# Attention edge loop: the row addition moved into PSUM accumulation, the ReLU fused on the Vector engine, the row weighting split between Vector and GpSimd, and the pipeline shortened by one step

A Trainium2 kernel in raw Bass, reviewed for correctness before it was run.

## The reference

~~~python
import numpy as np
import jax
import jax.numpy as jnp
def _softmax(x, axis=-1):
    return jax.nn.softmax(x, axis=axis)
def _gelu(x):
    return jax.nn.gelu(x, approximate=True)
def _silu(x):
    return jax.nn.silu(x)
def _sigmoid(x):
    return jax.nn.sigmoid(x)
def _layernorm(x, axis=-1, eps=1e-05):
    m = jnp.mean(x, axis=axis, keepdims=True)
    v = jnp.var(x, axis=axis, keepdims=True)
    return (x - m) / jnp.sqrt(v + eps)
def _scatter_add(tgt, idx, src, axis=0):
    return tgt.at[idx].add(src)
def _segment_sum(src, seg, n):
    return jax.ops.segment_sum(src, seg, n)
kernel_name = 'mk_gnn_resnorm_d2_gnn_r32_97d25c'
def setup_inputs(seed: int=0):
    np.random.seed(seed)
    _w = jnp.asarray
    def _rec_inputs():
        import jax
        import jax.numpy as jnp
        _gk = jax.random.key(seed)
        x = -0.0002117 + 1 * jax.random.normal(jax.random.fold_in(_gk, 1), (3125, 256), jnp.float32)
        src = jax.random.randint(jax.random.fold_in(_gk, 2), (50000,), 0, 3125, jnp.int32)
        dst = jax.random.randint(jax.random.fold_in(_gk, 3), (50000,), 0, 3125, jnp.int32)
        _o = jnp.argsort(dst, stable=True)
        src = src[_o]
        dst = dst[_o]
        edge_weight = jax.random.uniform(jax.random.fold_in(_gk, 13), (50000,), jnp.float32, 0.0, 1)
        return (x, src, dst, edge_weight)
    x, src, dst, edge_weight = _rec_inputs()
    def _L0_gnn_setup():
        import jax, jax.numpy as jnp
        import numpy as np
        N = 3125
        E = 100000
        F_IN = 256
        F_OUT = 256
        key = jax.random.key(seed)
        k1, k2, k3, k4, k5 = jax.random.split(key, 5)
        x = jax.random.normal(k1, (N, F_IN), dtype=jnp.float32)
        edge_row = jax.random.randint(k2, (E,), 0, N, dtype=jnp.int32)
        edge_col = jax.random.randint(k3, (E,), 0, N, dtype=jnp.int32)
        edge_val = jax.random.uniform(k4, (E,), dtype=jnp.float32)
        W = jax.random.normal(k5, (2 * F_IN, F_OUT), dtype=jnp.float32) * (1.0 / np.sqrt(2 * F_IN))
        b = jnp.zeros((F_OUT,), dtype=jnp.float32)
        return {'x': x, 'edge_row': edge_row, 'edge_col': edge_col, 'edge_val': edge_val, 'W': W, 'b': b}
    _L0_gnn_all = _L0_gnn_setup()
    _L0_gnn_in = {k: v for k, v in _L0_gnn_all.items() if k in ('W', 'b')}
    del _L0_gnn_all
    def _L1_gnn_setup():
        import jax, jax.numpy as jnp
        import numpy as np
        N = 50000
        D = 256
        H = 8
        C = D // H
        E = 12500
        NEG_SLOPE = 0.2
        def _gatv2_layer(x, src, dst, Wl, Wr, att, b):
            n = x.shape[0]
            xl = (x @ Wl).reshape(n, H, C)
            xr = (x @ Wr).reshape(n, H, C)
            e = jax.nn.leaky_relu(xl[src] + xr[dst], NEG_SLOPE)
            score = jnp.einsum('ehc,hc->eh', e, att)
            smax = jax.ops.segment_max(score, dst, num_segments=n)
            ex = jnp.exp(score - smax[dst])
            denom = jax.ops.segment_sum(ex, dst, num_segments=n)
            alpha = ex / jnp.maximum(denom[dst], 1e-16)
            out = jax.ops.segment_sum(alpha[:, :, None] * xl[src], dst, num_segments=n)
            return out.reshape(n, H * C) + b
        key = jax.random.key(seed)
        ks = jax.random.split(key, 12)
        inp = {'edge_index': jax.random.randint(ks[0], (2, E), 0, N, dtype=jnp.int64) if jax.config.jax_enable_x64 else jax.random.randint(ks[0], (2, E), 0, N), 'node_embedding': jax.random.normal(ks[1], (N, D), jnp.float32) * 0.1}
        for i in range(2):
            inp[f'Wl{i}'] = jax.random.normal(ks[2 + 4 * i], (D, D), jnp.float32) / np.sqrt(D).astype(np.float32)
            inp[f'Wr{i}'] = jax.random.normal(ks[3 + 4 * i], (D, D), jnp.float32) / np.sqrt(D).astype(np.float32)
            inp[f'att{i}'] = jax.random.normal(ks[4 + 4 * i], (H, C), jnp.float32) / np.sqrt(C).astype(np.float32)
            inp[f'b{i}'] = jnp.zeros((D,), jnp.float32)
        return inp
    _L1_gnn_all = _L1_gnn_setup()
    _L1_gnn_in = {k: v for k, v in _L1_gnn_all.items() if k in ('Wl0', 'Wr0', 'att0', 'b0', 'Wl1', 'Wr1', 'att1', 'b1')}
    del _L1_gnn_all
    return {'x': x, 'src': src, 'dst': dst, 'edge_weight': edge_weight, 'L0_gnn_W': _L0_gnn_in['W'], 'L0_gnn_b': _L0_gnn_in['b'], 'L1_gnn_Wl0': _L1_gnn_in['Wl0'], 'L1_gnn_Wr0': _L1_gnn_in['Wr0'], 'L1_gnn_att0': _L1_gnn_in['att0'], 'L1_gnn_b0': _L1_gnn_in['b0'], 'L1_gnn_Wl1': _L1_gnn_in['Wl1'], 'L1_gnn_Wr1': _L1_gnn_in['Wr1'], 'L1_gnn_att1': _L1_gnn_in['att1'], 'L1_gnn_b1': _L1_gnn_in['b1']}
def reference(x, src, dst, edge_weight, L0_gnn_W, L0_gnn_b, L1_gnn_Wl0, L1_gnn_Wr0, L1_gnn_att0, L1_gnn_b0, L1_gnn_Wl1, L1_gnn_Wr1, L1_gnn_att1, L1_gnn_b1):
    import jax
    import jax.numpy as jnp
    def _L0_gnn_ref(x, edge_row, edge_col, edge_val, W, b):
        import jax, jax.numpy as jnp
        import numpy as np
        N = 3125
        E = 100000
        F_IN = 256
        F_OUT = 256
        gathered = edge_val[:, None] * x[edge_col]
        support = jax.ops.segment_sum(gathered, edge_row, num_segments=N)
        h = jnp.concatenate([x, support], axis=1)
        out = h @ W + b
        return jax.nn.relu(out)
    def _L1_gnn_ref(edge_index, node_embedding, Wl0, Wr0, att0, b0, Wl1, Wr1, att1, b1):
        import jax, jax.numpy as jnp
        import numpy as np
        N = 50000
        D = 256
        H = 8
        C = D // H
        E = 12500
        NEG_SLOPE = 0.2
        def _gatv2_layer(x, src, dst, Wl, Wr, att, b):
            n = x.shape[0]
            xl = (x @ Wl).reshape(n, H, C)
            xr = (x @ Wr).reshape(n, H, C)
            e = jax.nn.leaky_relu(xl[src] + xr[dst], NEG_SLOPE)
            score = jnp.einsum('ehc,hc->eh', e, att)
            smax = jax.ops.segment_max(score, dst, num_segments=n)
            ex = jnp.exp(score - smax[dst])
            denom = jax.ops.segment_sum(ex, dst, num_segments=n)
            alpha = ex / jnp.maximum(denom[dst], 1e-16)
            out = jax.ops.segment_sum(alpha[:, :, None] * xl[src], dst, num_segments=n)
            return out.reshape(n, H * C) + b
        n = node_embedding.shape[0]
        loops = jnp.arange(n, dtype=edge_index.dtype)
        src = jnp.concatenate([edge_index[0], loops])
        dst = jnp.concatenate([edge_index[1], loops])
        x = node_embedding
        for Wl, Wr, att, b in ((Wl0, Wr0, att0, b0), (Wl1, Wr1, att1, b1)):
            tmp = _gatv2_layer(x, src, dst, Wl, Wr, att, b)
            x = x + jax.nn.gelu(tmp, approximate=False)
        return x
    edge_index = jnp.stack([src, dst])
    x = _layernorm(x + _L0_gnn_ref(x, src, dst, edge_weight, L0_gnn_W, L0_gnn_b), axis=-1)
    x = _layernorm(x + _L1_gnn_ref(edge_index, x, L1_gnn_Wl0, L1_gnn_Wr0, L1_gnn_att0, L1_gnn_b0, L1_gnn_Wl1, L1_gnn_Wr1, L1_gnn_att1, L1_gnn_b1), axis=-1)
    return x
_drawn_inputs = setup_inputs
def setup_inputs(seed=0):
    import zlib
    import numpy as np
    out = dict(_drawn_inputs(seed))
    spreads = {'L0_gnn_b': (0.0, 0.1), 'L1_gnn_b0': (0.0, 0.1), 'L1_gnn_b1': (0.0, 0.304)}
    factors = {}
    for name, (base, spread) in spreads.items():
        noise = np.random.default_rng([zlib.crc32(name.encode()), seed]).standard_normal(out[name].shape)
        drawn = base * np.exp(spread * noise) if base else spread * noise
        out[name] = jnp.asarray(drawn.astype(out[name].dtype))
    for name, factor in factors.items():
        out[name] = (out[name] * factor).astype(out[name].dtype)
    return out
~~~

## The kernel before

This version passed the check below.

Parts that the change does not touch are left out, as marked.

~~~python
import concourse.bass as bass
from concourse import mybir
from contextlib import ExitStack
FP32 = mybir.dt.float32
BF16 = mybir.dt.bfloat16
I32 = mybir.dt.int32
ALU = mybir.AluOpType
ACT = mybir.ActivationFunctionType
AX = mybir.AxisListType.X
P = 128
N, D, H, E = 3125, 256, 8, 50000
C = D // H
NT = -(-N // P)
NP = NT * P
TAIL = N - (NT - 1) * P
NB = -(-E // P)
EB = NB + 1
EP = EB * P
G = 4
PAIRS = (NB + 2 * NT - 1) // 2
NI = -(-2 * PAIRS // G) * G
NG = NI // G
IR = NI // G
K = P // H
WG = K // G
NW = -(-NI // K)
RING = 3 * WG
LAG = 2 * WG - 1
LINE = H * (K + 1) + P
NJ = NT - 1
VS = EB // G + NJ
XW = D + H
RW = D + 2 * H
UW = D + 1
BIG = 1.0e30
NO_EDGE_DST = float(NP + 800)
NOWHERE = 5000.0
SKIP = 60000.0
PIECES = 5
SLOPE = 0.2
EPS = 1e-5
LAST_EDGES = E - (P - 1) * EB
# ... lines 43 to 49 left out
def build(nc, x, src, dst, edge_weight, W0, b0, gat, out):
    top = ExitStack()
    def sb(name, shape, dt):
        return top.enter_context(nc.sbuf_tensor(name, shape, dt))
    def dram(name, shape, dt):
        return nc.dram_tensor(name, shape, dt)
# ... lines 56 to 65 left out
    def stage():
# ... lines 67 to 74 left out
        def sem(name):
            sems.append(nc.alloc_semaphore(name=f"s{k}_{name}"))
            return sems[-1]
        ps = lambda name, shape: ctx.enter_context(nc.psum_tensor(f"p{k}_{name}", shape, FP32))
        return ctx, sem, ps
    with top:
# ... lines 81 to 98 left out
        X = sb("X", [P, NT * D], FP32)
        Xv = X[:, :].rearrange("p (t d) -> p t d", d=D)
        gath = sb("gath", [P, RING * G * RW], FP32)
        ROWS = gath[:, :].rearrange("p (i w) -> p i w", w=RW)
        node = sb("node", [P, NT * (RW + D)], FP32)
        ACC = node[:, 0:NT * RW].rearrange("p (t w) -> p t w", t=NT)
        TARGET = node[:, NT * RW:].rearrange("p (t w) -> p t w", t=NT)
        SUP = node[:, 0:NT * D].rearrange("p (t d) -> p t d", t=NT)
        WGT = node[:, NT * RW:NT * RW + NI]
        POSI = node[:, NT * RW + NI:NT * RW + 2 * NI].bitcast(I32)
        NLOC = sb("NLOC", [P, NI], FP32)
        END = sb("END", [P, NI], FP32)
        SRCI = sb("SRCI", [P, NI], I32)
        JROW = sb("JROW", [1, P], I32)
        JP = sb("JP", [1, NI // 2], I32)
        FIRST = sb("FIRST", [P, P], FP32)
        RST = sb("RST", [P, NW, P + 1], FP32)
        OWN = sb("OWN", [P, NT, H], FP32)
        LBC = sb("LBC", [P, 4, G * P], BF16)
        OHT = sb("OHT", [P, 2, G * P], FP32)
        OH = sb("OH", [P, 2, G, P], FP32)
        work = sb("work", [P, 2 * G * D + 2 * G * (D + H)], FP32)
        Z = work[:, 0:2 * G * D].rearrange("p (s w) -> p s w", s=2)
        T = work[:, 2 * G * D:].rearrange("p (s w) -> p s w", s=2)
        ctx, sem, ps = stage()
        with ctx:
            M = node[:, 0:NT * EB]
            CUM = gath[:, 0:NT * EB]
# ... lines 127 to 129 left out
            WL = tmp_w[:, 2 * EB:3 * EB]
            SF = tmp_w[:, 3 * EB:4 * EB]
            DF = tmp_w[:, 4 * EB:5 * EB]
            PV = tmp_w[:, 5 * EB:6 * EB]
            BK = tmp_w[:, 6 * EB:7 * EB]
            POS = tmp_w[:, 7 * EB:8 * EB]
            JUNK = tmp_w[:, 8 * EB:9 * EB]
            NX = tmp_w[:, 9 * EB:10 * EB]
            RESET = tmp_w[:, 0:NI]
            small = ctx.enter_context(nc.sbuf_tensor("prep_small", [P, 640], FP32))
            before = ctx.enter_context(nc.sbuf_tensor("before", [P, P], FP32))
            PC = small[:, 0:1].bitcast(I32)
            NC = small[:, 1:2].bitcast(I32)
            RT = small[:, 8:8 + NT]
            CD = small[:, 40:40 + NT + NJ]
            OFF = small[:, 96:96 + NT]
            BI = small[:, 128:128 + NJ].bitcast(I32)
            BI2 = small[:, 160:160 + NJ].bitcast(I32)
            FB = small[:, 192:192 + NJ]
            SLOTS = small[:, 224:224 + NJ]
            HALFI = small[:, 256:256 + NJ].bitcast(I32)
            HALF2 = small[:, 288:288 + NJ].bitcast(I32)
            S2 = small[:, 320:320 + NJ]
            OFS = small[:, 352:352 + NJ]
            DOF = small[:, 384:384 + NJ]
            VB = small[:, 416:416 + NJ]
            VBI = small[:, 448:448 + NJ].bitcast(I32)
            VBJ = small[:, 480:480 + NJ].bitcast(I32)
            JC = small[:, 512:512 + G + 1]
            JI = small[:, 520:520 + G + 1].bitcast(I32)
            BIX = small[:, 528:528 + G].bitcast(I32)
            BF = small[:, 536:536 + G]
            J128 = small[:, 544:544 + G]
            LE = small[:, 552:552 + G]
            PAST = JUNK[:, 0:G * NJ].rearrange("p (g j) -> p g j", g=G)
# ... lines 165 to 167 left out
            LB16 = ctx.enter_context(nc.sbuf_tensor("loc16", [P, G, P], BF16))
            TI = FIRST[:, :].bitcast(I32)
# ... lines 170 to 179 left out
            with nc.Block() as block:
                @block.sync
                def _(sp):
# ... lines 183 to 187 left out
                    sp.dma_start(PC[1:P, :], dst[0:(P - 1) * EB].rearrange("(p c) -> p c", c=EB)[:, EB - 1:EB],
                                 allow_slow_non_contiguous=True).then_inc(loaded, 16)
                    sp.dma_start(NC[0:P - 2, :], dst[EB:(P - 1) * EB].rearrange("(p c) -> p c", c=EB)[:, 0:1],
                                 allow_slow_non_contiguous=True).then_inc(loaded, 16)
                    sp.dma_start(NC[P - 2:P - 1, :], dst[(P - 1) * EB:(P - 1) * EB + 1].rearrange("(a c) -> a c", a=1)).then_inc(loaded, 16)
                    sp.dma_start(Xv[:, 0:NT - 1, :], x[0:(NT - 1) * P, :].rearrange("(t p) d -> p t d", p=P)).then_inc(x_loaded, 16)
# ... lines 194 to 202 left out
                    sp.dma_start(step_d[0, 0:NI].rearrange("(g p) -> p g", p=IR), JI[0:IR, 0:G],
                                 allow_slow_non_contiguous=True).then_inc(steps_stored, 16)
                    sp.dma_start(step_d[0, NI:].rearrange("(p a) -> p a", a=1), JI[:, G:G + 1],
                                 allow_slow_non_contiguous=True).then_inc(steps_stored, 16)
                    sp.wait_ge(steps_stored, 32)
                    sp.dma_start(JROW[0:1, :], step_d[:, NI:]).then_inc(steps_back, 16)
                    sp.dma_start(JP[0:1, :], step_d[:, 0:NI].rearrange("a (c two) -> a c two", two=2)[:, :, 0],
                                 allow_slow_non_contiguous=True).then_inc(steps_back, 16)
                    sp.dma_start(TI, step_d[:, NI:].broadcast_to([P, P])).then_inc(steps_back, 16)
                    sp.wait_ge(rows_ready, 1)
                    sp.dma_start(loc_d[:, :].rearrange("(g p) q -> p g q", p=IR), LB16[0:IR, :, :]).then_inc(loc_stored, 16)
# ... lines 214 to 216 left out
                def _(pool):
                    IMP = dict(allow_small_or_imprecise_dtypes=True)
                    pool.iota(tile_no[:, :], pattern=[[1, NT]], base=0, channel_multiplier=0, **IMP).then_inc(consts, 1)
                    pool.memset(ones[:, :], 1.0).then_inc(consts, 1)
                    pool.memset(ident[:, :], 0.0).then_inc(consts, 1)
                    pool.memset(before[:, :], 0.0).then_inc(consts, 1)
                    pool.iota(iota_row[:, :], pattern=[[1, P]], base=0, channel_multiplier=0, **IMP).then_inc(consts, 1)
# ... lines 224 to 233 left out
                    for row, flat in ((PS, src_d), (PD, dst_d), (PV2, prev_d), (PN, next_d), (PW, w_d), (PP, pos_d)):
                        for g in range(G):
                            pool.indirect_dma_start(row[:, g, :], None, flat[:, :],
                                                    bass.IndirectOffsetOnAxis(BIX[0:IR, g:g + 1], 0)).then_inc(rows_in, 16)
                @block.vector
                def _(dve):
# ... lines 240 to 345 left out
            with nc.Block() as block:
# ... lines 347 to 349 left out
                LOWC = work[:, NI:NI + NW]
                LINES = work[0:NW, 512:512 + LINE]
                NEAR = work[0:NW, 496:497]
                NO_EDGE = T[0:1, 1, 0:XW]
                RX = gath[:, 0:NW * P]
                FULL = NI // K
                BANKS = -(-NW // 4)
# ... lines 357 to 403 left out
        with ctx:
            U = gath[:, 0:4 * G * UW].rearrange("p (s g w) -> p s g w", s=4, g=G)
# ... lines 406 to 461 left out
        with ctx:
            U = gath[:, 0:4 * G * UW].rearrange("p (s g w) -> p s g w", s=4, g=G)
            LS = ctx.enter_context(nc.sbuf_tensor("src_local", [P, 2, G], FP32))
# ... lines 465 to 526 left out
        WB = sb("WB", [P, 4 * D], FP32)
        VEC = sb("VEC", [P, 3, D], FP32)
        STATS = sb("STATS", [P, NT, 8], FP32)
        MOM = sb("MOM", [P, NT, 2], FP32)
        RSTD = sb("RSTD", [P, NT, 2], FP32)
# ... lines 532 to 545 left out
        XS = gath[:, 0:8 * D].rearrange("p (s w) -> p s w", s=4)
        XT = gath[:, 8 * D:12 * D].rearrange("p (s w) -> p s w", s=2)
# ... lines 548 to 565 left out
        with ctx:
# ... lines 567 to 571 left out
            O = work[:, 0:2 * D].rearrange("p (s d) -> p s d", s=2)
# ... lines 573 to 633 left out
        for layer, (Wl, Wr, att, bias) in enumerate(gat):
            ctx, sem, ps = stage()
            with ctx:
# ... lines 637 to 645 left out
                LR = part(0, 8 * XW).rearrange("p (s k w) -> p s k w", s=4, k=2)
                LIN = part(8 * XW, D)
                ZR = part(8 * XW + D, 2 * D).rearrange("p (s w) -> p s w", s=2)
                S8 = part(8 * XW + 3 * D, H)
                with nc.Block() as block:
                    @block.sync
                    def _(sp):
# ... lines 653 to 657 left out
                        def one(t, s, turn):
                            sp.wait_ge(linear, t + 1)
                            sp.dma_start(tab_d[bass.ds(P * t, P), :], LR[:, s, 0, 0:XW]).then_inc(rows_stored[s], 16)
                        lagged(sp, one, 0)
                        for s in range(4):
                            sp.wait_ge(rows_stored[s], 16 * len(range(s, NT, 4)))
                    @block.gpsimd
                    def _(pool):
                        def copy(t, s):
                            if past(t, 4):
                                pool.wait_ge(transposed, t - 3)
                            pool.tensor_copy(XS[:, s, 0:D].unsqueeze(1), Xv[:, bass.ds(t, 1), :]).then_inc(copied, 1)
                        def one(t, s, turn):
                            if exists(t, 3):
# ... lines 672 to 677 left out
                    def _(act):
                        def evacuate(t, s):
                            act.wait_ge(transposed, t + 1)
                            if past(t, 2):
                                act.wait_ge(product, t - 1)
                            act.activation(XT[:, s % 2, 0:D], psum_t[s % 2][:, 0:D], ACT.Copy).then_inc(evacuated, 1)
                        def one(t, s, turn):
                            if exists(t, 1):
                                evacuate(t + 1, (s + 1) % 4)
                            if exists(t):
                                act.wait_ge(product, t + 1)
                                if past(t, 4):
                                    act.wait_ge(rows_stored[s], 16 * turn)
                                act.activation(LR[:, s, :, 0:D], psum_o[s % 2][:, :].rearrange("p (k d) -> p k d", k=2), ACT.Copy).then_inc(rows_copied, 1)
                            if exists(t, -2):
                                act.wait_ge(self_ready, t - 1)
# ... lines 694 to 697 left out
                    def _(pe):
# ... lines 699 to 705 left out
                        def one(t, s, turn):
# ... lines 707 to 711 left out
                            for k in range(2):
                                ins = pe.matmul(psum_o[s % 2][:, :], XT[:, s % 2, k * P:(k + 1) * P], WB[:, 2 * k * D:2 * (k + 1) * D],
                                                start=(k == 0), stop=(k == 1))
                            ins.then_inc(product, 1)
                        transpose(0, 0)
                        pe.wait_ge(w_in, 64)
                        lagged(pe, one, 0)
                    @block.vector
                    def _(dve):
                        dve.wait_ge(w_in, 64)
                        dve.tensor_scalar(VEC[:, 1, :], VEC[:, 2, :], SLOPE, None, ALU.mult).then_inc(att_ready, 1)
                        dve.wait_ge(att_ready, 1)
                        dve.tensor_scalar(VEC[:, 2, :], VEC[:, 2, :], 1.0 - SLOPE, None, ALU.mult).then_inc(att_ready, 1)
                        dve.wait_ge(att_ready, 2)
                        def one(t, s, turn):
                            now, prev = exists(t), past(t, 1)
                            o = (s - 1) % 4
                            if now:
                                dve.wait_ge(rows_copied, t + 1)
                                if prev:
                                    dve.wait_ge(relu_ready, t)
                                dve.tensor_tensor(LIN, LR[:, s, 0, 0:D], VEC[:, 1, :], ALU.mult).then_inc(lin_ready, 1)
                                if past(t, 2):
                                    dve.wait_ge(sums_ready, t - 1)
                                dve.tensor_tensor(ZR[:, s % 2, :], LR[:, s, 0, 0:D], LR[:, s, 1, 0:D], ALU.add).then_inc(z_ready, 1)
                            if prev:
                                if past(t, 2):
                                    dve.wait_ge(self_ready, t - 1)
                                else:
                                    dve.wait_ge(relu_ready, t)
                                dve.tensor_reduce(S8, ZR[:, o % 2, :].rearrange("p (h c) -> p h c", c=C), AX, ALU.add).then_inc(sums_ready, 1)
                            if now:
                                dve.wait_ge(lin_ready, t + 1)
                                dve.tensor_reduce(LR[:, s, 0, D:D + H], LIN.rearrange("p (h c) -> p h c", c=C), AX, ALU.add).then_inc(linear, 1)
                                dve.wait_ge(z_ready, t + 1)
                                dve.scalar_tensor_tensor(ZR[:, s % 2, :], ZR[:, s % 2, :], 0.0, VEC[:, 2, :], ALU.max, ALU.mult).then_inc(relu_ready, 1)
                            if prev:
                                dve.wait_ge(sums_ready, t)
                                dve.tensor_tensor(OWN[:, bass.ds(t - 1, 1), :], S8.unsqueeze(1), LR[:, o, 0, D:D + H].unsqueeze(1), ALU.add).then_inc(self_ready, 1)
                        lagged(dve, one, 1)
            ctx, sem, ps = stage()
            with ctx:
# ... lines 754 to 757 left out
                BY_ROW, FINAL = cols[:, 0:P], cols[:, P:2 * P]
                KX = H * (K + 1)
                LASTS, FIRSTS = rows[0:1, 0:KX], rows[0:1, KX:2 * KX]
                CARRIED, FACTOR, HANDED = rows[:, 2 * KX:2 * KX + 2], rows[:, 2 * KX + 2:2 * KX + 2 + H], rows[:, 2 * KX:2 * KX + 2 + H]
                def own_buf(name, shape):
                    return ctx.enter_context(nc.sbuf_tensor(f"{name}{layer}", shape, FP32))
                SC = own_buf("scores", [P, 2, H, K])
                FWD = own_buf("forward", [P, P + 1])
                BWD = own_buf("backward", [P, P + 1])
                SHIFTED = own_buf("shifted", [P, K, H])
                CR = own_buf("carries", [P, 2 + H])
                GROW = own_buf("grow", [P, H])
                LN = own_buf("lines", [1, 2, LINE])
                line = own_buf("line", [1, 2 * (KX + 6) + 2 * P + H])
                NEXT = KX + 4
                RUNS, BACKS = line[0:1, 0:KX], line[0:1, NEXT:NEXT + KX]
                BOTH = line[0:1, 0:2 * (NEXT + 2)].rearrange("p (b w) -> p b w", b=2)[:, :, 0:KX].rearrange("p b (h k) -> p b h k", h=H)[:, :, :, 0:K]
                ENDS = line[0:1, 2 * NEXT + 4:2 * NEXT + 4 + 2 * P]
                DROP = line[0:1, 2 * NEXT + 4 + 2 * P:2 * NEXT + 4 + 2 * P + H]
                def by_head(a):
                    return a.rearrange("p (h k) -> p h k", h=H)
                loc_in = [sem(f"loc_in{k}") for k in range(4)]
                line_in = [sem(f"line_in{k}") for k in range(2)]
                gathered = [sem(f"gathered{k}") for k in range(RING)]
                hot_t, expanded, z_ready, relu_ready, weighted, scored = (
                    sem("hot_t"), sem("expanded"), sem("z_ready"), sem("relu_ready"), sem("weighted"), sem("scored"))
                by_row, ends_ready, in_rows, carried, copied, grow_ready = (
                    sem("by_row"), sem("ends_ready"), sem("in_rows"), sem("carried"), sem("copied"), sem("grow_ready"))
                handed, maxima, final, shifted, exps, grown, risen = (
                    sem("handed"), sem("maxima"), sem("final"), sem("shifted"), sem("exps"), sem("grown"), sem("risen"))
                near, hots, by_dve, summed, added, chain, set_up = (
                    sem("near"), sem("hots"), sem("by_dve"), sem("summed"), sem("added"), sem("chain"), sem("set_up"))
                STEPS = NG + LAG + WG + 1
                def groups(u):
                    return min(WG, NG - WG * u)
                def chunk_at(t, lag):
                    u = (t - lag) // WG
                    return u if (t - lag) % WG == 0 and 0 <= u < NW else None
                def at_chunk(u, n):
                    i = K * u % (RING * G)
                    return ROWS[:, i:i + n, :]
                def slots(q, g0, g1):
                    i = G * (q % RING)
                    return ROWS[:, i + g0:i + g1, :]
                def weigh(eng, q, g0, g1):
                    V = slots(q, g0, g1)
                    R = V[:, :, 0:D].rearrange("p g (h c) -> p g h c", h=H)
                    return eng.tensor_tensor(R, R, V[:, :, D:XW].unsqueeze(3).broadcast_to([P, g1 - g0, H, C]), ALU.mult)
                with nc.Block() as block:
                    @block.sync
                    def _(sp):
# ... lines 809 to 812 left out
                        for q in range(NG):
                            if q % WG == 0 and q:
                                lines(q // WG - 1)
                            if q >= 4:
                                sp.wait_ge(hot_t, q - 3)
                            sp.dma_start(LBC[:, q % 4, :], locals_of(q)).then_inc(loc_in[q % 4], 16)
                        lines(NW - 1)
                    @block.gpsimd
                    def _(pool):
                        def gather(q):
                            if q >= RING:
                                pool.wait_ge(summed, q - RING + 1)
                            pool.nop(nofuse=True)
                            for g in range(G):
                                i = G * q + g
                                pool.indirect_dma_start(ROWS[:, i % (RING * G), 0:XW], None, tab_d[:, :],
                                                        bass.IndirectOffsetOnAxis(SRCI[:, i:i + 1], 0)).then_inc(gathered[q % RING], 16)
                        for q in range(NG):
                            gather(q)
                    @block.tensor
                    def _(pe):
                        def expand(q):
                            tiles = tiles_of(pe, 2 * q, 2)
                            pe.wait_ge(hot_t, q + 1)
                            if q >= 2:
                                pe.wait_ge(z_ready, q - 1)
                            for g in range(G):
                                ins = pe.matmul(expd[q % 2][:, g // 2, (g % 2) * D:(g % 2 + 1) * D], OHT[:, q % 2, g * P:(g + 1) * P],
                                                TARGET[:, bass.ds(tiles[g // 2], 1), :], start=True, stop=True)
                            ins.then_inc(expanded, 1)
                        pe.wait_ge(set_up, 1)
                        expand(0)
                        for t in range(STEPS):
                            if t + 1 < NG:
                                expand(t + 1)
                            u = chunk_at(t, WG)
                            if u is not None:
                                pe.wait_ge(scored, WG * u + groups(u))
                                if u:
                                    pe.wait_ge(shifted, 2 * u)
                                pe.transpose(BY_ROW, SC[:, u % 2].rearrange("p h k -> p (h k)"), ident[:, :]).then_inc(by_row, 1)
                            u = chunk_at(t, WG + 1)
                            if u is not None:
                                pe.wait_ge(ends_ready, u + 1)
                                pe.transpose(by_head(LASTS)[:, :, 1:K + 1], FWD[:, P:P + 1], ident[:, :])
                                pe.transpose(by_head(FIRSTS)[:, :, 1:K + 1], BWD[:, 0:1], ident[:, :]).then_inc(in_rows, 1)
                            if u is not None:
                                pe.wait_ge(copied, u + 1)
                                pe.transpose(CARRIED[:, 0:1], ENDS[:, 0:P], ident[0:1, 0:1])
                                pe.transpose(CARRIED[:, 1:2], ENDS[:, P:2 * P], ident[0:1, 0:1])
                                pe.matmul(FACTOR, LN[0:1, u % 2, KX:KX + P], DROP, start=True, stop=True).then_inc(grow_ready, 1)
                            u = chunk_at(t, WG + 2)
                            if u is not None:
                                pe.wait_ge(maxima, u + 1)
                                pe.transpose(FINAL, BWD[:, 0:P], ident[:, :]).then_inc(final, 1)
                            a = t - LAG
                            if 0 <= a < NG:
                                pe.wait_ge(hots, a + 1)
                                pe.wait_ge(by_dve, a + 1)
                                pe.wait_ge(added, 2 * a)
                                for g in range(G):
                                    ins = pe.matmul(sums[g // 2][:, 0:RW], OH[:, a % 2, g, :], slots(a, g, g + 1)[:, 0, :], start=(g % 2 == 0), stop=(g % 2 == 1))
                                ins.then_inc(summed, 1)
                    @block.vector
                    def _(dve):
# ... lines 878 to 880 left out
                        dve.memset(FWD[:, :], -BIG)
                        dve.memset(rows[0:1, 0:2 * KX], -BIG)
                        dve.memset(line[:, :], -BIG).then_inc(set_up, 1)
                        Zv = Z.rearrange("p s (k n) -> p s k n", k=2)
                        def add(q):
                            dve.wait_ge(gathered[q % RING], 64 * (q // RING + 1))
                            dve.wait_ge(expanded, q + 1)
                            if q >= 2:
                                dve.wait_ge(relu_ready, 2 * (q - 1))
                            dve.tensor_tensor(Zv[:, q % 2].rearrange("p k (g n) -> p k g n", g=2), expd[q % 2][:, :, :].rearrange("p k (g n) -> p k g n", g=2),
                                              slots(q, 0, G)[:, :, 0:D].rearrange("p (k g) n -> p k g n", k=2), ALU.add).then_inc(z_ready, 1)
                        def product(q):
                            if q == WG * (NW - 1):
                                dve.memset(SC[:, (NW - 1) % 2, :, G * groups(NW - 1):], -BIG)
                            dve.wait_ge(relu_ready, 2 * q + 2)
                            TR = Tv[:, q % 2, :, :, 0:C]
                            dve.tensor_tensor(TR, TR, VEC[:, 2, :].rearrange("p (h c) -> p h c", h=H).unsqueeze(1).broadcast_to([P, G, H, C]),
                                              ALU.mult).then_inc(weighted, 1)
                        def score(q):
                            k = G * (q % WG)
                            dve.wait_ge(weighted, q + 1)
                            dve.tensor_reduce(SC[:, q // WG % 2, :, k:k + G].rearrange("p h k -> p k h"), Tv[:, q % 2], AX, ALU.add).then_inc(scored, 1)
                        def ends(u):
                            dve.wait_ge(by_row, u + 1)
                            if u:
                                dve.wait_ge(final, u)
                            link(dve.tensor_tensor_scan(FWD[:, 1:P + 1], RST[:, u, 0:P], BY_ROW, -BIG, ALU.add, ALU.max))
                            dve.tensor_tensor_scan(BWD[:, ::-1], RST[:, u, :][:, ::-1], FWD[:, ::-1], -BIG, ALU.add, ALU.max).then_inc(ends_ready, 1)
                        def carry(u):
                            LOWS = LN[0:1, u % 2, 0:KX]
# ... lines 911 to 918 left out
                        def maximum(u):
# ... lines 920 to 924 left out
                            link(dve.tensor_tensor_scan(FWD[:, 1:P + 1], RST[:, u, 0:P], BY_ROW, CR[:, 0:1], ALU.add, ALU.max))
                            dve.tensor_tensor_scan(BWD[:, 0:P][:, ::-1], RST[:, u, 1:P + 1][:, ::-1], FWD[:, 1:P + 1][:, ::-1], CR[:, 1:2], ALU.add, ALU.max).then_inc(maxima, 1)
                        def shift(u):
                            n = G * groups(u)
                            TOP = FINAL.rearrange("p (h k) -> p k h", h=H)[:, 0:n, :]
                            dve.wait_ge(final, u + 1)
                            if u:
                                dve.wait_ge(exps, u)
                            dve.tensor_tensor(SHIFTED[:, 0:n, :], SC[:, u % 2, :, 0:n].rearrange("p h k -> p k h"), TOP, ALU.subtract).then_inc(shifted, 1)
                            dve.tensor_tensor(at_chunk(u, n)[:, :, XW:RW], TOP, END[:, K * u:K * u + n].unsqueeze(2).broadcast_to([P, n, H]),
                                              ALU.mult).then_inc(shifted, 1)
                        def add_sum(a, k, tiles):
                            j = tiles[2 * (a % WG) + k]
                            dve.wait_ge(summed, a + 1)
                            if a or k:
                                dve.wait_ge(added, 2 * a + k)
                            dve.tensor_tensor(ACC[:, bass.ds(j, 1), :], ACC[:, bass.ds(j, 1), :], sums[k][:, 0:RW].unsqueeze(1), ALU.add).then_inc(added, 1)
                        def grow(u, tile):
                            R = ACC[:, bass.ds(tile, 1), 0:D].rearrange("p a (h c) -> p (a h) c", h=H)
                            S = ACC[:, bass.ds(tile, 1), D:XW].rearrange("p a h -> p (a h)")
                            dve.wait_ge(grown, u + 1)
                            dve.wait_ge(added, 2 * WG * u)
                            dve.tensor_tensor(R, R, GROW[:, :].unsqueeze(2).broadcast_to([P, H, C]), ALU.mult)
                            link(dve.tensor_tensor(S, S, GROW[:, :], ALU.mult))
                        tiles = fresh = None
                        for t in range(STEPS):
                            a = t - LAG
                            if 0 <= a < NG and a % WG == 0:
                                fresh = tiles_of(dve, 2 * a, 2 * groups(a // WG))
                            if t < NG:
                                add(t)
                            u = chunk_at(t, WG + 1)
                            if u is not None:
                                ends(u)
                            v = chunk_at(t, WG + 2)
                            if v is not None:
                                maximum(v)
                            if 0 < t <= NG:
                                product(t - 1)
                                score(t - 1)
                            if 1 <= a <= NG:
                                add_sum(a - 1, 0, tiles)
                            if u is not None:
                                carry(u)
                            if 0 <= a < NG:
                                dve.wait_ge(exps, a // WG + 1)
                                weigh(dve, a, 0, G).then_inc(by_dve, 1)
                            if 1 <= a <= NG:
                                add_sum(a - 1, 1, tiles)
                            if v is not None:
# ... lines 975 to 980 left out
                    def _(act):
                        Tv = T.rearrange("p s (g h c) -> p s g h c", g=G, h=H)
                        def hot(q):
                            act.wait_ge(loc_in[q % 4], 16 * (q // 4 + 1))
                            if q >= 2:
                                act.wait_ge(expanded, q - 1)
                            act.activation(OHT[:, q % 2, :], LBC[:, q % 4, :], ACT.Abs, bias=minus_p[:, 0:1]).then_inc(near, 1)
                        def hot_end(q, n):
                            act.wait_ge(near, n)
                            act.activation(OHT[:, q % 2, :], OHT[:, q % 2, :], ACT.Relu, bias=ones[:, 0:1], scale=-1.0).then_inc(hot_t, 1)
                        def relu(q):
                            act.wait_ge(z_ready, q + 1)
                            z = Z[:, q % 2, :]
                            if q >= 2:
                                act.wait_ge(scored, q - 1)
                            act.activation(Tv[:, q % 2, :, :, 0:C], z.rearrange("p (g h c) -> p g h c", g=G, h=H), ACT.Relu).then_inc(relu_ready, 1)
                            act.activation(Tv[:, q % 2, :, :, C], slots(q, 0, G)[:, :, D:XW], ACT.Copy).then_inc(relu_ready, 1)
                        def own(a):
                            if a >= 2:
                                act.wait_ge(summed, a - 1)
                            for g in range(G):
                                i = G * a + g
                                ins = act.activation(OH[:, a % 2, g, :], iota_row[:, :], ACT.Abs, bias=NLOC[:, i:i + 1])
                            ins.then_inc(near, 1)
                        def own_end(a, n):
                            act.wait_ge(near, n)
                            act.activation(OH[:, a % 2], OH[:, a % 2], ACT.Relu, bias=ones[:, 0:1], scale=-1.0).then_inc(hots, 1)
                        def ends(u):
                            act.wait_ge(carried, u + 1)
                            act.activation(ENDS.rearrange("p (b h k) -> p b h k", b=2, h=H), BOTH, ACT.Copy).then_inc(copied, 1)
                        def exponent(u):
                            n = G * groups(u)
                            act.wait_ge(shifted, 2 * u + 2)
                            act.activation(at_chunk(u, n)[:, :, D:XW], SHIFTED[:, 0:n, :], ACT.Exp).then_inc(exps, 1)
                        def rise(u):
                            act.wait_ge(handed, u + 1)
                            if u:
                                act.wait_ge(grown, u)
                            act.activation(CR[:, 2:2 + H], CR[:, 2:2 + H], ACT.Relu).then_inc(risen, 1)
                        def factor(u):
                            act.wait_ge(risen, u + 1)
                            act.activation(GROW[:, :], CR[:, 2:2 + H], ACT.Exp, scale=-1.0).then_inc(grown, 1)
                        act.wait_ge(set_up, 1)
                        n = 0
                        for q in range(2):
                            n += 1
                            hot(q)
                            hot_end(q, n)
                        for t in range(STEPS):
# ... lines 1030 to 1034 left out
                            if 0 <= a < NG:
                                n += 1
                                own(a)
                            if t < NG:
                                relu(t)
                            if t + 2 < NG:
                                now += 1
                                hot_end(t + 2, now)
                            if 0 <= a < NG:
                                now += 1
                                own_end(a, now)
                            u = chunk_at(t, WG + 1)
                            if u is not None:
                                ends(u)
                            u = chunk_at(t, WG + 2)
                            if u is not None:
                                rise(u)
                                factor(u)
                                exponent(u)
            ctx, sem, ps = stage()
            with ctx:
                XL = TARGET
                x1_in = sem("x1_in")
                SW = work[:, 0:NT * H].rearrange("p (t h) -> p t h", h=H)
                DN, SHARE, EDGE = [work[:, k * NT * H:(k + 1) * NT * H].rearrange("p (t h) -> p t h", h=H) for k in (1, 2, 3)]
# ... lines 1060 to 1066 left out
                with nc.Block() as block:
# ... lines 1068 to 1084 left out
                    def _(dve):
# ... lines 1086 to 1098 left out
                        for k in range(PIECES):
                            Y = XL[:, piece(k)]
                            A = ACC[:, piece(k), 0:D]
                            link(dve.tensor_tensor(split(A), split(A), by_head(EDGE[:, piece(k)]), ALU.mult))
                            dve.wait_ge(own_ready, k + 1)
                            link(dve.tensor_tensor(Y, Y, A, ALU.add))
                            dve.tensor_tensor(Y, Y, VEC[:, 0, :].unsqueeze(1).broadcast_to([P, NT // PIECES, D]), ALU.add).then_inc(gelu_in, 1)
                    @block.scalar
                    def _(act):
# ... lines 1108 to 1114 left out
        with ctx:
            summed, chain, moments, rooted, normed, stored = (sem("summed"), sem("chain"), sem("moments"), sem("rooted"), sem("normed"), sem("stored"))
            with nc.Block() as block:
# ... lines 1118 to 1129 left out
                def _(pool):
                    for k in range(PIECES):
                        pool.tensor_tensor(Xv[:, piece(k)], Xv[:, piece(k)], X1[:, piece(k)], ALU.add).then_inc(summed, 1)
                @block.scalar
                def _(act):
                    act.wait_ge(moments, 1)
                    act.activation(RSTD[:, :, 0], MOM[:, :, 1], ACT.Sqrt).then_inc(rooted, 1)
_INS = ['x', 'src', 'dst', 'edge_weight', 'L0_gnn_W', 'L0_gnn_b', 'L1_gnn_Wl0', 'L1_gnn_Wr0', 'L1_gnn_att0', 'L1_gnn_b0',
        'L1_gnn_Wl1', 'L1_gnn_Wr1', 'L1_gnn_att1', 'L1_gnn_b1']
def kernel(**inputs):
# ... lines 1140 to 1144 left out
    for name in _INS:
        a = np.ascontiguousarray(inputs[name])
        arrays[f"in_{name}"] = a
        ins.append(nc.dram_tensor(f"in_{name}", a.shape, mybir.dt.from_np(a.dtype), kind="ExternalInput").ap())
    out = nc.dram_tensor("out_0", (N, D), FP32, kind="ExternalOutput").ap()
# ... lines 1150 to 1154 left out
~~~

## The change

The loop used to expand target rows on TensorE, add source rows on VectorE, apply ReLU on ScalarE and multiply by the attention vector on VectorE. Now TensorE adds the gathered rows with an identity matmul that opens each PSUM bank, and the one-hot matmuls accumulate on top. VectorE reads that sum once with a fused max and multiply. This removes the `Z` buffer and one pipeline step, so `LAG` and the chunk offsets drop by one, and half of the weighting by the exponentials goes to GpSimd.

~~~diff
--- before.py
+++ after.py
@@ -24,9 +24,9 @@
 K = P // H
 WG = K // G
 NW = -(-NI // K)
 RING = 3 * WG
-LAG = 2 * WG - 1
+LAG = 2 * WG - 2
 LINE = H * (K + 1) + P
 NJ = NT - 1
 VS = EB // G + NJ
 XW = D + H
@@ -117,9 +117,8 @@
         LBC = sb("LBC", [P, 4, G * P], BF16)
         OHT = sb("OHT", [P, 2, G * P], FP32)
         OH = sb("OH", [P, 2, G, P], FP32)
         work = sb("work", [P, 2 * G * D + 2 * G * (D + H)], FP32)
-        Z = work[:, 0:2 * G * D].rearrange("p (s w) -> p s w", s=2)
         T = work[:, 2 * G * D:].rearrange("p (s w) -> p s w", s=2)
         ctx, sem, ps = stage()
         with ctx:
             M = node[:, 0:NT * EB]
@@ -778,16 +777,16 @@
                     return a.rearrange("p (h k) -> p h k", h=H)
                 loc_in = [sem(f"loc_in{k}") for k in range(4)]
                 line_in = [sem(f"line_in{k}") for k in range(2)]
                 gathered = [sem(f"gathered{k}") for k in range(RING)]
-                hot_t, expanded, z_ready, relu_ready, weighted, scored = (
-                    sem("hot_t"), sem("expanded"), sem("z_ready"), sem("relu_ready"), sem("weighted"), sem("scored"))
+                hot_t, expanded, lin_ready, weighted, scored = (
+                    sem("hot_t"), sem("expanded"), sem("lin_ready"), sem("weighted"), sem("scored"))
                 by_row, ends_ready, in_rows, carried, copied, grow_ready = (
                     sem("by_row"), sem("ends_ready"), sem("in_rows"), sem("carried"), sem("copied"), sem("grow_ready"))
                 handed, maxima, final, shifted, exps, grown, risen = (
                     sem("handed"), sem("maxima"), sem("final"), sem("shifted"), sem("exps"), sem("grown"), sem("risen"))
-                near, hots, by_dve, summed, added, chain, set_up = (
-                    sem("near"), sem("hots"), sem("by_dve"), sem("summed"), sem("added"), sem("chain"), sem("set_up"))
+                near, hots, by_pool, by_dve, summed, added, chain, set_up = (
+                    sem("near"), sem("hots"), sem("by_pool"), sem("by_dve"), sem("summed"), sem("added"), sem("chain"), sem("set_up"))
                 STEPS = NG + LAG + WG + 1
                 def groups(u):
                     return min(WG, NG - WG * u)
                 def chunk_at(t, lag):
@@ -826,33 +825,42 @@
                             for g in range(G):
                                 i = G * q + g
                                 pool.indirect_dma_start(ROWS[:, i % (RING * G), 0:XW], None, tab_d[:, :],
                                                         bass.IndirectOffsetOnAxis(SRCI[:, i:i + 1], 0)).then_inc(gathered[q % RING], 16)
-                        for q in range(NG):
-                            gather(q)
+                        for q in range(NG + RING - 2):
+                            a = q - RING + 2
+                            if a >= 0:
+                                pool.wait_ge(exps, a // WG + 1)
+                                weigh(pool, a, 0, 2).then_inc(by_pool, 1)
+                            if q < NG:
+                                gather(q)
                     @block.tensor
                     def _(pe):
                         def expand(q):
                             tiles = tiles_of(pe, 2 * q, 2)
+                            pe.wait_ge(gathered[q % RING], 64 * (q // RING + 1))
+                            if q >= 2:
+                                pe.wait_ge(weighted, q - 1)
+                            for k in range(2):
+                                pe.matmul(expd[q % 2][:, k, :].rearrange("p (g n) -> p g n", g=2), ident[:, :], slots(q, 2 * k, 2 * k + 2)[:, :, 0:D],
+                                          start=True, stop=False)
                             pe.wait_ge(hot_t, q + 1)
-                            if q >= 2:
-                                pe.wait_ge(z_ready, q - 1)
                             for g in range(G):
                                 ins = pe.matmul(expd[q % 2][:, g // 2, (g % 2) * D:(g % 2 + 1) * D], OHT[:, q % 2, g * P:(g + 1) * P],
-                                                TARGET[:, bass.ds(tiles[g // 2], 1), :], start=True, stop=True)
+                                                TARGET[:, bass.ds(tiles[g // 2], 1), :], start=False, stop=(g % 2 == 1))
                             ins.then_inc(expanded, 1)
                         pe.wait_ge(set_up, 1)
                         expand(0)
                         for t in range(STEPS):
                             if t + 1 < NG:
                                 expand(t + 1)
-                            u = chunk_at(t, WG)
+                            u = chunk_at(t, WG - 1)
                             if u is not None:
                                 pe.wait_ge(scored, WG * u + groups(u))
                                 if u:
                                     pe.wait_ge(shifted, 2 * u)
                                 pe.transpose(BY_ROW, SC[:, u % 2].rearrange("p h k -> p (h k)"), ident[:, :]).then_inc(by_row, 1)
-                            u = chunk_at(t, WG + 1)
+                            u = chunk_at(t, WG)
                             if u is not None:
                                 pe.wait_ge(ends_ready, u + 1)
                                 pe.transpose(by_head(LASTS)[:, :, 1:K + 1], FWD[:, P:P + 1], ident[:, :])
                                 pe.transpose(by_head(FIRSTS)[:, :, 1:K + 1], BWD[:, 0:1], ident[:, :]).then_inc(in_rows, 1)
@@ -860,15 +868,16 @@
                                 pe.wait_ge(copied, u + 1)
                                 pe.transpose(CARRIED[:, 0:1], ENDS[:, 0:P], ident[0:1, 0:1])
                                 pe.transpose(CARRIED[:, 1:2], ENDS[:, P:2 * P], ident[0:1, 0:1])
                                 pe.matmul(FACTOR, LN[0:1, u % 2, KX:KX + P], DROP, start=True, stop=True).then_inc(grow_ready, 1)
-                            u = chunk_at(t, WG + 2)
+                            u = chunk_at(t, WG + 1)
                             if u is not None:
                                 pe.wait_ge(maxima, u + 1)
                                 pe.transpose(FINAL, BWD[:, 0:P], ident[:, :]).then_inc(final, 1)
                             a = t - LAG
                             if 0 <= a < NG:
                                 pe.wait_ge(hots, a + 1)
+                                pe.wait_ge(by_pool, a + 1)
                                 pe.wait_ge(by_dve, a + 1)
                                 pe.wait_ge(added, 2 * a)
                                 for g in range(G):
                                     ins = pe.matmul(sums[g // 2][:, 0:RW], OH[:, a % 2, g, :], slots(a, g, g + 1)[:, 0, :], start=(g % 2 == 0), stop=(g % 2 == 1))
@@ -880,26 +889,22 @@
                         dve.memset(SC[:, :, :, :], -BIG)
                         dve.memset(FWD[:, :], -BIG)
                         dve.memset(rows[0:1, 0:2 * KX], -BIG)
                         dve.memset(line[:, :], -BIG).then_inc(set_up, 1)
-                        Zv = Z.rearrange("p s (k n) -> p s k n", k=2)
-                        def add(q):
-                            dve.wait_ge(gathered[q % RING], 64 * (q // RING + 1))
-                            dve.wait_ge(expanded, q + 1)
-                            if q >= 2:
-                                dve.wait_ge(relu_ready, 2 * (q - 1))
-                            dve.tensor_tensor(Zv[:, q % 2].rearrange("p k (g n) -> p k g n", g=2), expd[q % 2][:, :, :].rearrange("p k (g n) -> p k g n", g=2),
-                                              slots(q, 0, G)[:, :, 0:D].rearrange("p (k g) n -> p k g n", k=2), ALU.add).then_inc(z_ready, 1)
                         def product(q):
                             if q == WG * (NW - 1):
                                 dve.memset(SC[:, (NW - 1) % 2, :, G * groups(NW - 1):], -BIG)
-                            dve.wait_ge(relu_ready, 2 * q + 2)
-                            TR = Tv[:, q % 2, :, :, 0:C]
-                            dve.tensor_tensor(TR, TR, VEC[:, 2, :].rearrange("p (h c) -> p h c", h=H).unsqueeze(1).broadcast_to([P, G, H, C]),
-                                              ALU.mult).then_inc(weighted, 1)
+                            dve.wait_ge(expanded, q + 1)
+                            for k in range(2):
+                                ins = dve.scalar_tensor_tensor(Tv[:, q % 2, 2 * k:2 * k + 2, :, 0:C].rearrange("p g h c -> p g h c"),
+                                                               expd[q % 2][:, k, :].rearrange("p (g h c) -> p g h c", g=2, h=H), 0.0,
+                                                               VEC[:, 2, :].rearrange("p (h c) -> p h c", h=H).unsqueeze(1).broadcast_to([P, 2, H, C]),
+                                                               ALU.max, ALU.mult)
+                            ins.then_inc(weighted, 1)
                         def score(q):
                             k = G * (q % WG)
                             dve.wait_ge(weighted, q + 1)
+                            dve.wait_ge(lin_ready, q + 1)
                             dve.tensor_reduce(SC[:, q // WG % 2, :, k:k + G].rearrange("p h k -> p k h"), Tv[:, q % 2], AX, ALU.add).then_inc(scored, 1)
                         def ends(u):
                             dve.wait_ge(by_row, u + 1)
                             if u:
@@ -950,26 +955,24 @@
                         for t in range(STEPS):
                             a = t - LAG
                             if 0 <= a < NG and a % WG == 0:
                                 fresh = tiles_of(dve, 2 * a, 2 * groups(a // WG))
-                            if t < NG:
-                                add(t)
-                            u = chunk_at(t, WG + 1)
+                            u = chunk_at(t, WG)
                             if u is not None:
                                 ends(u)
-                            v = chunk_at(t, WG + 2)
+                            v = chunk_at(t, WG + 1)
                             if v is not None:
                                 maximum(v)
-                            if 0 < t <= NG:
-                                product(t - 1)
-                                score(t - 1)
+                            if t < NG:
+                                product(t)
+                                score(t)
                             if 1 <= a <= NG:
                                 add_sum(a - 1, 0, tiles)
                             if u is not None:
                                 carry(u)
                             if 0 <= a < NG:
                                 dve.wait_ge(exps, a // WG + 1)
-                                weigh(dve, a, 0, G).then_inc(by_dve, 1)
+                                weigh(dve, a, 2, G).then_inc(by_dve, 1)
                             if 1 <= a <= NG:
                                 add_sum(a - 1, 1, tiles)
                             if v is not None:
                                 shift(v)
@@ -988,14 +991,12 @@
                         def hot_end(q, n):
                             act.wait_ge(near, n)
                             act.activation(OHT[:, q % 2, :], OHT[:, q % 2, :], ACT.Relu, bias=ones[:, 0:1], scale=-1.0).then_inc(hot_t, 1)
                         def relu(q):
-                            act.wait_ge(z_ready, q + 1)
-                            z = Z[:, q % 2, :]
+                            act.wait_ge(gathered[q % RING], 64 * (q // RING + 1))
                             if q >= 2:
                                 act.wait_ge(scored, q - 1)
-                            act.activation(Tv[:, q % 2, :, :, 0:C], z.rearrange("p (g h c) -> p g h c", g=G, h=H), ACT.Relu).then_inc(relu_ready, 1)
-                            act.activation(Tv[:, q % 2, :, :, C], slots(q, 0, G)[:, :, D:XW], ACT.Copy).then_inc(relu_ready, 1)
+                            act.activation(Tv[:, q % 2, :, :, C], slots(q, 0, G)[:, :, D:XW], ACT.Copy).then_inc(lin_ready, 1)
                         def own(a):
                             if a >= 2:
                                 act.wait_ge(summed, a - 1)
                             for g in range(G):
@@ -1020,8 +1021,9 @@
                         def factor(u):
                             act.wait_ge(risen, u + 1)
                             act.activation(GROW[:, :], CR[:, 2:2 + H], ACT.Exp, scale=-1.0).then_inc(grown, 1)
                         act.wait_ge(set_up, 1)
+                        relu(0)
                         n = 0
                         for q in range(2):
                             n += 1
                             hot(q)
@@ -1034,20 +1036,20 @@
                                 hot(t + 2)
                             if 0 <= a < NG:
                                 n += 1
                                 own(a)
-                            if t < NG:
-                                relu(t)
+                            if t + 1 < NG:
+                                relu(t + 1)
                             if t + 2 < NG:
                                 now += 1
                                 hot_end(t + 2, now)
                             if 0 <= a < NG:
                                 now += 1
                                 own_end(a, now)
-                            u = chunk_at(t, WG + 1)
+                            u = chunk_at(t, WG)
                             if u is not None:
                                 ends(u)
-                            u = chunk_at(t, WG + 2)
+                            u = chunk_at(t, WG + 1)
                             if u is not None:
                                 rise(u)
                                 factor(u)
                                 exponent(u)
~~~

## The check

The check is the build for the chip, then a run in the instruction-level simulator with its race detector on. The run must end, and the outputs must be finite and agree with the reference within bounds. The ways it can end:

A. it passes
B. a data race: two accesses to the same memory (SBUF, PSUM or DRAM) that nothing orders, a PSUM bank conflict among them
C. a semaphore race: a wait that different increments can meet, or an increment or clear that is not ordered with a wait and can change what the wait sees
D. deadlock or hang: instructions wait on each other for ever, whether the build finds the cycle, the simulator stops, or the run times out
E. NaN or inf turns up in an output or on the way
F. wrong values: finite, but they differ from the reference by more than the check allows
G. a read of memory that was never written or still holds another tile's data, or an access out of bounds
H. the build refuses the kernel: no space, an operand or instruction that the hardware rules do not allow, or a check of the builder such as low-precision accumulation
I. the chip stops the program with an error

## The review, before the run

Sizes: NG=110, WG=4, NW=28, RING=12, LAG=6, STEPS=121. The last chunk has two groups.

**PSUM accumulation in `expd`.** Each identity matmul writes 512 fp32 columns, exactly one bank, with `start=True`. The one-hot matmuls then use `start=False` on the two 256-column halves. The PSUM page of the Trainium skill says a start clears the bits over the bank, and later matmuls add where the bit is set. All 512 bits are set, so both halves add. `stop=(g % 2 == 1)` closes each bank on its last matmul. A checker that tracked groups by exact column range might object to the first half, but bank tracking does not.

Reuse is safe: expand(q) waits `weighted >= q-1`, so product(q-2) has finished reading those banks. Non-finite source rows would now spread across partitions, but `sums` already contracts the same rows over partitions.

**`T`.** product(q) overwrites what score(q-2) read on the same engine. score(q-1) waits `weighted >= q`, set by product(q-1), which follows score(q-2). ScalarE's copy into column C waits `scored >= q-1`. score(q) waits both `weighted` and `lin_ready` at q+1.

DVE's write of `0:C` and ScalarE's write of `C` in the same buffer are now unordered. They interleave at stride 33 but share no byte. Only a detector working on bounding ranges would report them.

**Ring slots.**
- gather(q) waits `summed >= q-11`. sums(q-12) itself waited `by_pool` and `by_dve`.
- The identity read and the `lin` copy of a slot precede `scored`, hence `exps`, hence either weighting.
- GpSimd takes g 0..1 and DVE g 2..3, which are disjoint rows.
- PE and ScalarE both wait `gathered` at 64·(q//12+1). The next 64 cannot start before `summed`, which follows both waits.

**Deadlock.**
- GpSimd weighs a=q-10 before gather(q). For a=4u it needs exps(u), produced at ScalarE step 4u+5.
- By PE step 4u+5, expand(4u+6) needs only gather(4u+6), and gathers through 4u+9 are already issued.
- gather(4u+9) needs sums(4u-3), at PE step 4u+3.
- PE step 4u+3 transposes after score(4u+3), which DVE runs in its own step 4u+3 from the expansion issued at PE step 4u+2.
- At 4u+4, DVE `ends`, PE `in_rows`, DVE `carry`, ScalarE `ends` and PE `copied` run in that order with no cycle.
- At 4u+5, `maximum`, FINAL, `shift` and `exponent` follow. weigh(4u) on DVE comes at 4u+6.
- score(t) needs relu(t), issued at ScalarE step t-1 before any chunk wait of that step.

**Tail.** by_row(27) at t=111 waits scored=110, the total. sums(109) runs at t=115 and add_sum(109) at t=116, both below 121. GpSimd loops 120 times and gives all 110 `by_pool` increments. relu(0) plus relu(t+1) gives 110 `lin_ready`.

**Chunk buffers.** SC, FWD, BWD, `line`, CR and GROW keep their relative order, because scoring, chunk offsets and LAG all moved by one. The SC memset at q=108 follows shift(25) at step 105. The dropped `z_ready` and `relu_ready` are not needed for any of these.

**Operands.** The fused instruction reads one PSUM and one SBUF tensor, allowed by the PSUM page. It has three free dimensions as written, while the earlier visible use has one. The output folds to [33,16][1,32] because 264 = 8·33, the PSUM input to 512 contiguous, and the vector to [0,2][1,256]. A two-dimension limit would therefore still be met if the builder folds. GpSimd touches only SBUF.

**Numerics.** max(xl+xr, 0)·att·0.8 plus the linear column is the same formula. The identity product adds only zeros.

**Least trust:** the fused `product`, both for its operand shape and for its write interleaved with the ScalarE copy.

Chances: A 66, B 11, C 2, D 4, E 2, F 4, G 2, H 8, I 1.

Forecast: A

## The result

The version passed the check. It also gave the right result on a Trainium2 chip.

## Why

No earlier try and no run with a part left out is shown. The explanation rests on the code and on the two passes. Every slip named below was not run.

**The sum inside PSUM.** The identity matmul for each `k` writes 512 fp32 columns with `start=True, stop=False`. The one-hot matmuls then add to the two 256-column halves with `start=False, stop=(g % 2 == 1)`. The PSUM page of the Trainium skill says a start clears the bits of the whole bank, and a matmul without it adds where the bit is set. The opening matmul sets all 512 columns, so both halves add.

Had the one-hot matmuls kept the old `start=True`, the even `g` would have cleared the bank's bits and overwritten its half. The odd `g` would have done the same to the other half. On a chip the source row would be lost in both halves, with finite wrong scores.

**Reuse of `expd`.** `pe.wait_ge(weighted, q - 1)` holds expand(q) until the second instruction of product(q-2) has finished. That instruction is the last reader of the same parity. Expand(q) and product(q-1) use opposite parities of `expd`, which are different banks.

**Source rows.** The add on VectorE used to be the one waiter on `gathered`. Now TensorE reads the rows as well, ScalarE no longer waits behind that add, and each of the two waits 64·(q//12+1). The next 64 increments on that semaphore come from gather(q+12), which waits `summed >= q+1`. That sum follows TensorE's own wait in program order. It also waits `by_pool`, hence `exps`, and ScalarE issues that exponent after relu(q). So no later increments can meet either wait early.

**Column C of `T`.** score(q) waits both `weighted` and `lin_ready` at q+1. Without the second wait it could have read the column from two groups earlier. ScalarE refills it only after `scored >= q-1`. VectorE writes columns `0:C` and ScalarE writes column `C`, so they share no byte.

**The split weighting.** GpSimd takes g 0..1 and VectorE takes g 2..3. TensorE waits both `by_pool` and `by_dve` at a+1 before it sums. Without `by_pool`, half the rows could have been summed unweighted.

**The GpSimd queue.** This is the tightest place, because one in-order queue both weighs and gathers. Trip q weighs a=q-10 and then gathers q.
- If the distance were 6, weighing 4u would come before gather(4u+6). TensorE step 4u+5 expands 4u+6 before the FINAL transpose that `exps` of chunk u depends on. TensorE would wait for that gather while GpSimd waited for `exps`, a cycle.
- If the distance were 13, gather(q) would wait for sums(q-12), whose weighing comes one trip later on the same queue.
- Distances 7 to 12 avoid both cycles, and 10 lies inside.

The loop runs 120 trips, so `by_pool` reaches 110. A loop left at `range(NG)` would have stopped at 100, and TensorE would have waited for ever.

**The shorter pipeline.** Scoring moved from step t+1 to step t for group t. The chunk offsets and `LAG` each fell by one, so the distances among them are unchanged. weigh(4u) on VectorE runs at step 4u+6, one step after `exponent` of chunk u. With 28 chunks, the last `BY_ROW` transpose is at step 111, the last `FINAL` transpose at step 113 and the last add at step 116, inside 121 steps.

**What stays open.** The passes do not show whether the detector compared the stride-33 writes byte by byte or found them ordered in time. The bodies of `lines`, `carry` and `maximum`, and the place where `grow` is called, are partly left out, so their order rests on the pass itself.

## On a chip

A simulator pass leaves open whether the chip's real timing and its fp32 matmul through the identity keep the result within bounds; the stated right result on a Trainium2 chip answers that for the run that was made. The skill's SBUF page says a VectorE instruction with two SBUF inputs and a GpSimd instruction that reads SBUF lock each other out, which bears on the split weighting as lost time only. The gain in time is shown nowhere.

## The review in hindsight

The review forecast A, and that was right. Two steps decided it. The first was the reading of the PSUM flags, "All 512 bits are set, so both halves add."

The second was the walk through GpSimd's queue with numbers, from "GpSimd weighs a=q-10 before gather(q)" to "gather(4u+9) needs sums(4u-3), at PE step 4u+3." The change put new waits on the queue whose gathers feed TensorE, ScalarE and VectorE, so a cycle had to be ruled out. The walk closed it.

The review put the least trust in the fused `product`, for its operand shape and for the write interleaved with ScalarE's copy. Both were accepted. It had already found the facts that speak for this: no shared byte, one PSUM input, and dimensions that fold.

No real flaw shows. The walk could have gone one step further and given the range of the distance that avoids both cycles (7 to 12), which tells how much slack the choice of 10 has.

## What to carry to other kernels

When an elementwise add moves into PSUM accumulation, check that the opening matmul covers every column later added to, and that no other matmul into that bank carries a start flag before the group's last matmul. When work is added to a queue that also issues the loads, work out the range of distances at which neither the load waits for later work nor the work waits for a later load, and count the tail trips. When one waiter on a DMA semaphore becomes two and the next round refills the slot that both read, show that the next round follows both waits.
